# Two group-normalised self-attention layers over eight images, with split-precision matmuls

A Trainium2 kernel in raw Bass, and a series of changes to it. Each change is traced through the code, then its result is given.

The kernel first scales the key weights, splits every weight chunk into a high and a low part through `probs` and `probs_t`, and stores the parts to `split` in DRAM. It then runs 16 images in one loop, eight per layer: group normalisation, projections, attention over 8 heads of 64 channels, output projection and residual. sp moves data, pe multiplies and transposes into PSUM, act forms high parts and exponentials, dve forms low parts, maxima and sums, and pool normalises and applies scales. Every buffer is a fixed tensor reused from image to image, some with two to four slots. Only semaphores order the engines, and most of their targets grow with the loop index.

## The inputs

The reference program's inputs, by name, type and shape:

~~~text
x: float32 [8, 512, 32, 32]
L0_conv_norm_w: float32 [512]
L0_conv_norm_b: float32 [512]
L0_conv_qkv_w: float32 [1536, 512]
L0_conv_qkv_b: float32 [1536]
L0_conv_proj_w: float32 [512, 512]
L0_conv_proj_b: float32 [512]
L1_conv_gn_scale: float32 [512]
L1_conv_gn_bias: float32 [512]
L1_conv_wq: float32 [512, 512]
L1_conv_bq: float32 [512]
L1_conv_wk: float32 [512, 512]
L1_conv_bk: float32 [512]
L1_conv_wv: float32 [512, 512]
L1_conv_bv: float32 [512]
L1_conv_wp: float32 [512, 512]
L1_conv_bp: float32 [512]
~~~

## The kernel

This version passes the check below.

~~~python
from contextlib import ExitStack
import concourse.bass as bass
from concourse import mybir
F32 = mybir.dt.float32
F32R = mybir.dt.float32r
ALU = mybir.AluOpType
ACT = mybir.ActivationFunctionType
AX = mybir.AxisListType
P = 128
LAYERS, B, C, T = 2, 8, 512, 1024
N = LAYERS * B
HEADS, CH = 8, 64
GROUP = 16
CT = C // P
QT = T // P
G = HEADS * QT
LAG = 3
HALF = 512
NG = G // 4
NP = 2 * CT
KSCALE = 1.0 / 8.0
EPS = 1e-5
UNITS = HEADS + 2 * CT
CHUNKS = UNITS // 2
RES = 3
RES_PER = [len(range(s, NP, RES)) for s in range(RES)]
QK_PIECES = {0: (0, 0, 6), 1: (0, 6, 12), 3: (1, 0, 4), 4: (1, 4, 8), 5: (1, 8, 12)}
TERMS = ((0, 0), (0, 1), (1, 0))
def attention_blocks(nc, x, weights, params, gn_params, consts, hidden, split, out):
    ctx = ExitStack()
    with ctx:
        def sb(name, shape, dt=F32):
            return ctx.enter_context(nc.sbuf_tensor(name, shape, dt))
        def sem(name):
            return ctx.enter_context(nc.semaphore(name))
        wqk = sb("wqk", [P, HEADS, 2, CT, P], F32R)
        wvp = sb("wvp", [P, CT, 2, HALF], F32R)
        xin = sb("xin", [P, 2, T])
        xn = sb("xn", [P, 2, CT, T], F32R)
        va = sb("va", [P, CT + 1, 2 * T], F32R)
        q_hl = sb("q_hl", [P, 2, T], F32R)
        q_lh = sb("q_lh", [P, 2, T], F32R)
        k_lh = sb("k_lh", [P, 2, T], F32R)
        probs = sb("probs", [P, LAG, T])
        probs_t = sb("probs_t", [P, 2, QT, HALF], F32R)
        head_out = sb("head_out", [P, HALF])
        res = sb("res", [P, RES, HALF])
        cst = sb("cst", [P, 2, P])
        par = sb("par", [P, 20])
        qk_bias = sb("qk_bias", [P, HEADS])
        k_scale = sb("k_scale", [P, 1])
        gn_par = sb("gn_par", [P, 2 * CT])
        neg_max = sb("neg_max", [P, 4])
        row_sum = sb("row_sum", [P, 4])
        row_inv = sb("row_inv", [P, 4])
        bn_part = sb("bn_part", [P, 2, 2, 6])
        bn_mv = sb("bn_mv", [P, 2, 2])
        g_mean = sb("g_mean", [P, 2])
        g_dev = sb("g_dev", [P, 2])
        g_sq = sb("g_sq", [P, 2])
        g_spread = sb("g_spread", [P, 2])
        g_var = sb("g_var", [P, 2])
        minus_half = sb("minus_half", [P, 2])
        g_rstd = sb("g_rstd", [P, 2])
        g_scale = sb("g_scale", [P, 2])
        g_ms = sb("g_ms", [P, 2])
        g_shift = sb("g_shift", [P, 2])
        ident = cst[:, 0, :]
        gmat = cst[:, 1, :]
        ps_s = ctx.enter_context(nc.psum_tensor("ps_s", [P, 4, HALF], F32))
        ps_t = ctx.enter_context(nc.psum_tensor("ps_t", [P, 2, HALF], F32))
        ps_pv = ctx.enter_context(nc.psum_tensor("ps_pv", [P, HALF], F32))
        ps_qk = ctx.enter_context(nc.psum_tensor("ps_qk", [P, HALF], F32))
        v_view = va[:, 1:CT + 1, :].rearrange("p r (h t c) -> p (r h) t c", h=2, t=QT)
        a_view = va[:, 0:CT, :].rearrange("p r (w t) -> p r w t", w=2)
        s_const = sem("s_const")
        s_par = sem("s_par")
        s_gnpar = sem("s_gnpar")
        s_kscale = sem("s_kscale")
        s_qkbias = sem("s_qkbias")
        s_chunk = [sem("s_chunk0"), sem("s_chunk1")]
        s_kscaled = sem("s_kscaled")
        s_whigh = sem("s_whigh")
        s_wlow = sem("s_wlow")
        s_wstored = [sem("s_wstored0"), sem("s_wstored1")]
        s_wqk = sem("s_wqk")
        s_wvp = [sem(f"s_wvp{i}") for i in range(CT)]
        s_x = sem("s_x")
        s_stats = sem("s_stats")
        s_gmean = sem("s_gmean")
        s_spread = sem("s_spread")
        s_gspread = sem("s_gspread")
        s_gvar = sem("s_gvar")
        s_shift = sem("s_shift")
        s_applied = sem("s_applied")
        s_xhigh = sem("s_xhigh")
        s_xlow = sem("s_xlow")
        s_dve = sem("s_dve")
        s_pool = sem("s_pool")
        s_qk = sem("s_qk")
        s_qkhigh = sem("s_qkhigh")
        s_qklow = sem("s_qklow")
        s_swap = [sem("s_swap0"), sem("s_swap1")]
        s_v = sem("s_v")
        s_vhigh = sem("s_vhigh")
        s_vlow = sem("s_vlow")
        s_score = sem("s_score")
        s_max = sem("s_max")
        s_exp = sem("s_exp")
        s_inv = sem("s_inv")
        s_norm = sem("s_norm")
        s_trans = sem("s_trans")
        s_phigh = sem("s_phigh")
        s_plow = sem("s_plow")
        s_pv = sem("s_pv")
        s_olow = sem("s_olow")
        s_osum = sem("s_osum")
        s_ohigh = sem("s_ohigh")
        s_o = sem("s_o")
        s_proj = sem("s_proj")
        s_y = sem("s_y")
        s_res = [sem(f"s_res{i}") for i in range(RES)]
        s_out = [sem(f"s_out{i}") for i in range(RES)]
        def image(t, b):
            return t[b].rearrange("(ct p) n -> p ct n", p=P)
        def wait_apart(eng, *waits):
            for _, value in waits:
                if not isinstance(value, int):
                    eng.compute_val(value)
            eng.wait_ge(s_const, 16)
            for semaphore, value in waits:
                eng.wait_ge(semaphore, value)
        block = ctx.enter_context(nc.Block())
        @block.sync
        def _(sp):
            def swap_q(n, h):
                sp.wait_ge(s_qklow, 16 * n + 2 * h + 2)
                s = h % 2
                sp.dma_start(q_lh[0:CH, s, :].bitcast(F32), q_hl[CH:P, s, :].bitcast(F32)).then_inc(s_swap[s], 16)
                sp.dma_start(q_lh[CH:P, s, :].bitcast(F32), q_hl[0:CH, s, :].bitcast(F32)).then_inc(s_swap[s], 16)
            def load_x(pair, m, x_free):
                dst = xin[:, :, :]
                wait_apart(sp, (s_xlow, x_free))
                with sp.If(m < B):
                    sp.dma_start(dst, image(x, m % B)[:, 2 * pair:2 * pair + 2, :]).then_inc(s_x, 16)
                with sp.Else():
                    sp.dma_start(dst, image(hidden, m % B)[:, 2 * pair:2 * pair + 2, :]).then_inc(s_x, 16)
            def load_unit(dst, layer, unit, s):
                sp.dma_start(dst, split[layer, unit]).then_inc(s, 16)
            sp.dma_start(xin[:, :, :], image(x, 0)[:, 0:2, :]).then_inc(s_x, 16)
            sp.dma_start(gn_par[:, :], gn_params[0]).then_inc(s_gnpar, 16)
            sp.dma_start(par[:, :], params[0]).then_inc(s_par, 16)
            sp.dma_start(cst[:, :, :], consts).then_inc(s_const, 16)
            with sp.Fori(0, LAYERS) as l:
                for c in range(2):
                    sp.dma_start(probs[:, c, :], weights[l, c]).then_inc(s_chunk[c], 16)
                for c in range(CHUNKS):
                    sp.wait_ge(s_wlow, CHUNKS * l + c + 1)
                    for w in range(2):
                        sp.dma_start(split[l, 2 * c:2 * c + 2, :, w * HALF:(w + 1) * HALF].rearrange("u p n -> p u n"),
                                     probs_t[:, w, 2 * (c % 2):2 * (c % 2) + 2, :].bitcast(F32))\
                            .then_inc(s_wstored[c % 2], 16)
                    if c + 2 < CHUNKS:
                        sp.dma_start(probs[:, c % 2, :], weights[l, c + 2]).then_inc(s_chunk[c % 2], 16)
                wait_apart(sp, *((s_wstored[s], 16 * CHUNKS * (l + 1)) for s in range(2)))
            for h in range(HEADS):
                load_unit(wqk[:, h].rearrange("p w c n -> p (w c n)").bitcast(F32), 0, h, s_wqk)
            for ct in range(CT):
                load_unit(wvp[:, ct].rearrange("p w n -> p (w n)").bitcast(F32), 0, HEADS + ct, s_wvp[ct])
            sp.wait_ge(s_xlow, 2)
            sp.dma_start(xin[:, :, :], image(x, 0)[:, 2:4, :]).then_inc(s_x, 16)
            with sp.Fori(0, N) as n:
                layer = n // B
                swap_q(n, 0)
                sp.wait_ge(s_v, QT * n + QT)
                for o in range(CT):
                    load_unit(wvp[:, o].rearrange("p w n -> p (w n)").bitcast(F32), layer, HEADS + CT + o, s_wvp[o])
                sp.wait_ge(s_xlow, CT * n + CT)
                nxt = (n + 1) // B % LAYERS
                sp.dma_start(gn_par[:, :], gn_params[nxt]).then_inc(s_gnpar, 16)
                load_x(0, n + 1, CT * n + CT)
                def load_res(j):
                    o, k, s = j % CT, j // CT, j % RES
                    src = slice(k * HALF, (k + 1) * HALF)
                    if j >= RES:
                        wait_apart(sp, (s_out[s], 16 * (RES_PER[s] * n + j // RES)))
                    with sp.If(n < B):
                        sp.dma_start(res[:, s, :], image(x, n % B)[:, o, src]).then_inc(s_res[s], 16)
                    with sp.Else():
                        sp.dma_start(res[:, s, :], image(hidden, n % B)[:, o, src]).then_inc(s_res[s], 16)
                def store_res(j):
                    o, k, s = j % CT, j // CT, j % RES
                    dst = slice(k * HALF, (k + 1) * HALF)
                    wait_apart(sp, (s_y, NP * n + j + 1))
                    with sp.If(n < B):
                        sp.dma_start(image(hidden, n % B)[:, o, dst], res[:, s, :]).then_inc(s_out[s], 16)
                    with sp.Else():
                        sp.dma_start(image(out, n % B)[:, o, dst], res[:, s, :]).then_inc(s_out[s], 16)
                for h in range(1, HEADS):
                    swap_q(n, h)
                    if h == 1:
                        for j in range(RES):
                            load_res(j)
                wait_apart(sp, (s_qk, 2 * HEADS * n + 2 * HEADS))
                with sp.If(n % B == B - 1):
                    for h in range(HEADS):
                        load_unit(wqk[:, h].rearrange("p w c n -> p (w c n)").bitcast(F32), nxt, h, s_wqk)
                load_x(1, n + 1, CT * n + CT + 2)
                for j in range(NP):
                    store_res(j)
                    if j >= CT:
                        ct = j - CT
                        load_unit(wvp[:, ct].rearrange("p w n -> p (w n)").bitcast(F32), nxt, HEADS + ct, s_wvp[ct])
                    if 1 <= j and j + 2 < NP:
                        load_res(j + 2)
                sp.dma_start(par[:, :], params[nxt]).then_inc(s_par, 16)
                wait_apart(sp, *((s_out[s], 16 * RES_PER[s] * (n + 1)) for s in range(RES)))
            sp.wait_ge(s_par, 16 * (N + 1))
            sp.wait_ge(s_wqk, 16 * HEADS * (LAYERS + 1))
            for ct in range(CT):
                sp.wait_ge(s_wvp[ct], 16 * (2 * N + 1))
            sp.wait_ge(s_x, 16 * 2 * (N + 1))
        @block.gpsimd
        def _(pool):
            PER_GN = 6
            def gn_coeffs(m, pair):
                base = PER_GN * m
                c = 3 * pair
                w = gn_par[:, 2 * pair:2 * pair + 2]
                b = gn_par[:, CT + 2 * pair:CT + 2 * pair + 2]
                pool.wait_ge(s_gnpar, 16 * m + 16)
                pool.wait_ge(s_gvar, 2 * m + pair + 1)
                nc.gpsimd.tensor_tensor(g_rstd[:, :], g_var[:, :], minus_half[:, :], ALU.pow).then_inc(s_pool, 1)
                pool.wait_ge(s_pool, base + c + 1)
                nc.gpsimd.tensor_tensor(g_scale[:, :], g_rstd[:, :], w, ALU.mult).then_inc(s_pool, 1)
                pool.wait_ge(s_pool, base + c + 2)
                nc.gpsimd.tensor_tensor(g_ms[:, :], g_mean[:, :], g_scale[:, :], ALU.mult).then_inc(s_pool, 1)
                pool.wait_ge(s_pool, base + c + 3)
                nc.gpsimd.tensor_tensor(g_shift[:, :], b, g_ms[:, :], ALU.subtract).then_inc(s_shift, 1)
                wait_apart(pool, (s_shift, 2 * m + pair + 1))
                for i in range(2):
                    nc.gpsimd.tensor_scalar(xin[:, i, :], xin[:, i, :], g_scale[:, i:i + 1], g_shift[:, i:i + 1],
                                            ALU.mult, ALU.add).then_inc(s_applied, 1)
            def gn_low(m, pair, i):
                ct = 2 * pair + i
                pool.wait_ge(s_xhigh, CT * m + ct + 1)
                nc.gpsimd.tensor_tensor(xn[:, 1, ct, :], xin[:, i, :], xn[:, 0, ct, :].bitcast(F32),
                                        ALU.subtract).then_inc(s_xlow, 1)
            pool.wait_ge(s_kscale, 3)
            with pool.Fori(0, LAYERS) as l:
                for c in range(HEADS // 2):
                    wait_apart(pool, (s_chunk[c % 2], 16 * (CHUNKS // 2 * l + c // 2 + 1)))
                    k_part = probs[:, c % 2, :].rearrange("p (u n) -> p u n", n=P)[:, :, CH:P]
                    nc.gpsimd.tensor_scalar(k_part, k_part, KSCALE, 1.0, ALU.mult, ALU.mult).then_inc(s_kscaled, 1)
            for pair in range(2):
                gn_coeffs(0, pair)
                for i in range(2):
                    gn_low(0, pair, i)
            with pool.Fori(0, N) as n:
                wait_apart(pool, (s_par, 16 * n + 16))
                nc.gpsimd.tensor_scalar(qk_bias[:, :], par[:, 0:HEADS], k_scale[:, 0:1], 1.0,
                                        ALU.mult, ALU.mult).then_inc(s_qkbias, 1)
                def normalise(g):
                    s = g % LAG
                    wait_apart(pool, (s_inv, G * n + g + 1))
                    nc.gpsimd.tensor_scalar(probs[:, s, :], probs[:, s, :], row_inv[:, g % 4:g % 4 + 1], 1.0,
                                            ALU.mult, ALU.mult).then_inc(s_norm, 1)
                def split_out(k, before, count):
                    h = k // 2
                    r = slice(CH * (h % 2), CH * (h % 2) + CH)
                    cols = slice(HALF * (k % 2), HALF * (k % 2) + HALF)
                    wait_apart(pool, (before, count), (s_osum, NG * n + k + 1))
                    nc.gpsimd.tensor_scalar(a_view[r, h // 2, 0, cols], head_out[r, :], 1.0, 1.0,
                                            ALU.mult, ALU.mult).then_inc(s_ohigh, 1)
                    pool.wait_ge(s_ohigh, NG * n + k + 1)
                    nc.gpsimd.tensor_tensor(a_view[r, h // 2, 1, cols], head_out[r, :],
                                            a_view[r, h // 2, 0, cols].bitcast(F32), ALU.subtract).then_inc(s_o, 1)
                    pool.wait_ge(s_o, NG * n + k + 1)
                for g in range(G + LAG):
                    if 1 <= g <= G:
                        normalise(g - 1)
                    if g >= 7 and g % 4 == 3:
                        split_out((g - 7) // 4, s_norm, G * n + g)
                    if g == 57:
                        gn_coeffs(n + 1, 0)
                    if g in (59, 60):
                        gn_low(n + 1, 0, g - 59)
                    if g == 64:
                        gn_coeffs(n + 1, 1)
                    if g in (65, 66):
                        gn_low(n + 1, 1, g - 65)
                split_out(NG - 1, s_xlow, CT * n + 2 * CT)
        @block.scalar
        def _(act):
            def gn_high(m, ct):
                act.wait_ge(s_applied, CT * m + ct + 1)
                nc.scalar.activation(xn[:, 0, ct, :], xin[:, ct % 2, :], ACT.Copy).then_inc(s_xhigh, 1)
            with act.Fori(0, LAYERS) as l:
                for c in range(CHUNKS):
                    s = c % 2
                    act.wait_ge(s_chunk[s], 16 * (CHUNKS // 2 * l + c // 2 + 1))
                    if c < HEADS // 2:
                        act.wait_ge(s_kscaled, HEADS // 2 * l + c + 1)
                    if c >= 2:
                        act.wait_ge(s_wstored[s], 32 * (CHUNKS // 2 * l + c // 2))
                    nc.scalar.activation(probs_t[:, 0, 2 * s:2 * s + 2, :],
                                         probs[:, s, :].rearrange("p (u n) -> p u n", u=2), ACT.Copy).then_inc(s_whigh, 1)
            for ct in range(CT):
                gn_high(0, ct)
            with act.Fori(0, N) as n:
                def qk_high(i):
                    h, k = i // 2, i % 2
                    cols = slice(HALF * k, HALF * k + HALF)
                    act.wait_ge(s_qk, 16 * n + i + 1)
                    if i == 0:
                        act.wait_ge(s_qkbias, n + 1)
                    nc.scalar.activation(q_hl[0:CH, h % 2, cols], ps_qk[0:CH, :], ACT.Identity,
                                         bias=qk_bias[0:CH, h:h + 1])
                    nc.scalar.activation(k_lh[CH:P, h % 2, cols], ps_qk[CH:P, :], ACT.Identity,
                                         bias=qk_bias[CH:P, h:h + 1]).then_inc(s_qkhigh, 1)
                def v_high(t):
                    act.wait_ge(s_v, QT * n + t + 1)
                    nc.scalar.activation(v_view[:, :, t, 0:CH], ps_s[:, t % 4, :].rearrange("p (h c) -> p h c", h=HEADS),
                                         ACT.Copy).then_inc(s_vhigh, 1)
                def exp(g):
                    b = 2 * (g % 2)
                    act.wait_ge(s_max, G * n + g + 1)
                    nc.scalar.activation(probs[:, g % LAG, :].rearrange("p (b n) -> p b n", b=2), ps_s[:, b:b + 2, :],
                                         ACT.Exp, bias=neg_max[:, g % 4:g % 4 + 1],
                                         accum_out=row_sum[:, g % 4:g % 4 + 1]).then_inc(s_exp, 1)
                def probs_high(g, b):
                    act.wait_ge(s_trans, 2 * G * n + 2 * g + b + 1)
                    if g % 4 == 0 and b == 0 and g:
                        act.wait_ge(s_pv, NG * n + g // 4)
                    q = P * (g % 4)
                    nc.scalar.activation(probs_t[:, 0, 4 * b:4 * b + 4, q:q + P],
                                         ps_t[:, b, :].rearrange("p (k q) -> p k q", k=4), ACT.Copy).then_inc(s_phigh, 1)
                def out_low_half(k):
                    act.wait_ge(s_pv, NG * n + k + 1)
                    if k:
                        act.wait_ge(s_o, NG * n + k)
                    nc.scalar.activation(head_out[0:CH, :], ps_pv[CH:P, :], ACT.Copy).then_inc(s_olow, 1)
                qk_high(0)
                v_high(0)
                v_high(1)
                qk_high(1)
                for t in range(2, QT):
                    v_high(t)
                for g in range(G + LAG):
                    qt = g % QT
                    if g >= 7 and g % 4 == 3:
                        out_low_half((g - 7) // 4)
                    if g >= LAG:
                        probs_high(g - LAG, 0)
                        probs_high(g - LAG, 1)
                    if 1 <= g <= G:
                        exp(g - 1)
                    if g < G - QT and qt == 2:
                        qk_high(2 * (g // QT + 1))
                    if g < G - QT and qt == 6:
                        qk_high(2 * (g // QT + 1) + 1)
                    if g in (58, 59):
                        gn_high(n + 1, g - 58)
                    if g == 65:
                        gn_high(n + 1, 2)
                        gn_high(n + 1, 3)
                out_low_half(NG - 1)
        @block.vector
        def _(dve):
            PER_GN = 8
            nc.vector.memset(minus_half[:, :], -0.5).then_inc(s_kscale, 1)
            nc.vector.memset(k_scale[0:CH, :], 1.0).then_inc(s_kscale, 1)
            nc.vector.memset(k_scale[CH:P, :], KSCALE).then_inc(s_kscale, 1)
            def gn_stats(m, pair):
                c = PER_GN * m + 4 * pair
                dve.wait_ge(s_x, 16 * (2 * m + pair + 1))
                for i in range(2):
                    for k in range(2):
                        last = nc.vector.bn_stats(bn_part[:, i, k, :], xin[:, i, HALF * k:HALF * k + HALF])
                last.then_inc(s_dve, 1)
                wait_apart(dve, (s_dve, c + 1))
                for i in range(2):
                    last = nc.vector.bn_aggr(bn_mv[:, i, :], bn_part[:, i, :, :].rearrange("p k s -> p (k s)"))
                last.then_inc(s_stats, 1)
            def gn_spread(m, pair):
                c = PER_GN * m + 4 * pair
                dve.wait_ge(s_gmean, 2 * m + pair + 1)
                dve.wait_ge(s_stats, 2 * m + pair + 1)
                nc.vector.tensor_copy(g_mean[:, :], ps_qk[:, 0:2]).then_inc(s_dve, 1)
                dve.wait_ge(s_dve, c + 2)
                nc.vector.tensor_tensor(g_dev[:, :], bn_mv[:, :, 0], g_mean[:, :], ALU.subtract).then_inc(s_dve, 1)
                dve.wait_ge(s_dve, c + 3)
                nc.vector.tensor_tensor(g_sq[:, :], g_dev[:, :], g_dev[:, :], ALU.mult).then_inc(s_dve, 1)
                dve.wait_ge(s_dve, c + 4)
                nc.vector.tensor_tensor(g_spread[:, :], g_sq[:, :], bn_mv[:, :, 1], ALU.add).then_inc(s_spread, 1)
            def gn_var(m, pair):
                c = PER_GN * m + 4 * pair
                dve.wait_ge(s_gspread, 2 * m + pair + 1)
                nc.vector.tensor_scalar(g_var[:, :], ps_qk[:, 8:10], EPS, None, ALU.add).then_inc(s_gvar, 1)
            with dve.Fori(0, LAYERS) as l:
                for c in range(CHUNKS):
                    s = c % 2
                    dve.wait_ge(s_whigh, CHUNKS * l + c + 1)
                    src = probs[:, s, :].rearrange("p (u n) -> p u n", u=2)
                    nc.vector.tensor_tensor(probs_t[:, 1, 2 * s:2 * s + 2, :], src,
                                            probs_t[:, 0, 2 * s:2 * s + 2, :].bitcast(F32), ALU.subtract).then_inc(s_wlow, 1)
            for pair in range(2):
                gn_stats(0, pair)
                gn_spread(0, pair)
                gn_var(0, pair)
            with dve.Fori(0, N) as n:
                def qk_low(i):
                    h, k = i // 2, i % 2
                    cols = slice(HALF * k, HALF * k + HALF)
                    dve.wait_ge(s_qkhigh, 16 * n + i + 1)
                    nc.vector.scalar_tensor_tensor(q_hl[CH:P, h % 2, cols], ps_qk[0:CH, :], qk_bias[0:CH, h:h + 1],
                                                   q_hl[0:CH, h % 2, cols].bitcast(F32), ALU.add, ALU.subtract)
                    nc.vector.scalar_tensor_tensor(k_lh[0:CH, h % 2, cols], ps_qk[CH:P, :], qk_bias[CH:P, h:h + 1],
                                                   k_lh[CH:P, h % 2, cols].bitcast(F32),
                                                   ALU.add, ALU.subtract).then_inc(s_qklow, 1)
                def v_low(t):
                    dve.wait_ge(s_vhigh, QT * n + t + 1)
                    nc.vector.tensor_tensor(v_view[:, :, t, CH:P], ps_s[:, t % 4, :].rearrange("p (h c) -> p h c", h=HEADS),
                                            v_view[:, :, t, 0:CH].bitcast(F32), ALU.subtract).then_inc(s_vlow, 1)
                def row_max(g):
                    b = 2 * (g % 2)
                    dve.wait_ge(s_score, G * n + g + 1)
                    nc.vector.reduce_max(neg_max[:, g % 4:g % 4 + 1], ps_s[:, b:b + 2, :], AX.XY,
                                         negate=True).then_inc(s_max, 1)
                def row_inverse(g):
                    dve.wait_ge(s_exp, G * n + g + 1)
                    nc.vector.reciprocal(row_inv[:, g % 4:g % 4 + 1], row_sum[:, g % 4:g % 4 + 1]).then_inc(s_inv, 1)
                def probs_low(g, b):
                    dve.wait_ge(s_phigh, 2 * G * n + 2 * g + b + 1)
                    q = P * (g % 4)
                    nc.vector.tensor_tensor(probs_t[:, 1, 4 * b:4 * b + 4, q:q + P],
                                            ps_t[:, b, :].rearrange("p (k q) -> p k q", k=4),
                                            probs_t[:, 0, 4 * b:4 * b + 4, q:q + P].bitcast(F32),
                                            ALU.subtract).then_inc(s_plow, 1)
                def out_sum(k):
                    h = k // 2
                    r = slice(CH * (h % 2), CH * (h % 2) + CH)
                    dve.wait_ge(s_olow, NG * n + k + 1)
                    nc.vector.scalar_tensor_tensor(head_out[r, :], ps_pv[0:CH, :], par[0:CH, HEADS + h:HEADS + h + 1],
                                                   head_out[0:CH, :], ALU.add, ALU.add).then_inc(s_osum, 1)
                def add_residual(j):
                    o, s = j % CT, j % RES
                    dve.wait_ge(s_proj, NP * n + j + 1)
                    dve.wait_ge(s_res[s], 16 * (RES_PER[s] * n + j // RES + 1))
                    nc.vector.scalar_tensor_tensor(res[:, s, :], ps_s[:, j % 4, :], par[:, 2 * HEADS + o:2 * HEADS + o + 1],
                                                   res[:, s, :], ALU.add, ALU.add).then_inc(s_y, 1)
                qk_low(0)
                v_low(0)
                v_low(1)
                qk_low(1)
                for t in range(2, QT):
                    v_low(t)
                for g in range(G + LAG):
                    qt = g % QT
                    if g >= 7 and g % 4 == 3:
                        out_sum((g - 7) // 4)
                    if g == 56:
                        gn_spread(n + 1, 0)
                    if g == 57:
                        gn_var(n + 1, 0)
                    if g == 63:
                        gn_spread(n + 1, 1)
                    if g == 64:
                        gn_var(n + 1, 1)
                    if g >= LAG:
                        probs_low(g - LAG, 0)
                        probs_low(g - LAG, 1)
                    if g < G:
                        row_max(g)
                    if 1 <= g <= G:
                        row_inverse(g - 1)
                    if g < G - QT and qt == 2:
                        qk_low(2 * (g // QT + 1))
                    if g < G - QT and qt == 6:
                        qk_low(2 * (g // QT + 1) + 1)
                    if g == 50:
                        gn_stats(n + 1, 0)
                    if g == 61:
                        gn_stats(n + 1, 1)
                    if g > G:
                        add_residual(g - G - 1)
                add_residual(2)
                out_sum(NG - 1)
                for j in range(3, NP):
                    add_residual(j)
        @block.tensor
        def _(pe):
            def group_mean(m, pair):
                pe.wait_ge(s_stats, 2 * m + pair + 1)
                nc.tensor.matmul(ps_qk[:, 0:2], gmat, bn_mv[:, :, 0], start=True, stop=True).then_inc(s_gmean, 1)
            def group_spread(m, pair):
                pe.wait_ge(s_spread, 2 * m + pair + 1)
                nc.tensor.matmul(ps_qk[:, 8:10], gmat, g_spread[:, :], start=True, stop=True).then_inc(s_gspread, 1)
            pe.wait_ge(s_const, 16)
            for pair in range(2):
                if pair:
                    pe.wait_ge(s_gvar, pair)
                group_mean(0, pair)
                group_spread(0, pair)
            with pe.Fori(0, N) as n:
                def project_qk(i, lo, hi):
                    h, k = i // 2, i % 2
                    if lo == 0 and i > 0:
                        pe.wait_ge(s_qklow, 16 * n + i)
                    for j in range(lo, hi):
                        w, v = TERMS[j // CT]
                        last = nc.tensor.matmul(ps_qk[:, :], wqk[:, h, w, j % CT, :], xn[:, v, j % CT, HALF * k:HALF * k + HALF],
                                                start=j == 0, stop=j == 3 * CT - 1)
                    if hi == 3 * CT:
                        last.then_inc(s_qk, 1)
                def project_v(t):
                    if t == 0:
                        pe.wait_ge(s_par, 16 * n + 16)
                    if t >= 4:
                        pe.wait_ge(s_vlow, QT * n + t - 3)
                    if t == 0:
                        for ct in range(CT):
                            pe.wait_ge(s_wvp[ct], 16 * (2 * n + 1))
                    for j in range(3 * CT):
                        w, v = TERMS[j // CT]
                        last = nc.tensor.matmul(ps_s[:, t % 4, :], xn[:, v, j % CT, P * t:P * t + P], wvp[:, j % CT, w, :],
                                                start=j == 0, stop=j == 3 * CT - 1)
                    last.then_inc(s_v, 1)
                def scores(g):
                    h, qt, b = g // QT, g % QT, 2 * (g % 2)
                    s = h % 2
                    if qt == 0:
                        pe.wait_ge(s_qklow, 16 * n + 2 * h + 2)
                        pe.wait_ge(s_swap[s], 32 * (HEADS // 2 * n + h // 2 + 1))
                    if g < 2:
                        pe.wait_ge(s_vlow, QT * n + 6 + 2 * g)
                    else:
                        pe.wait_ge(s_exp, G * n + g - 1)
                    for q, first in ((q_hl, True), (q_lh, False)):
                        for k in range(2):
                            last = nc.tensor.matmul(ps_s[:, b + k, :], q[:, s, P * qt:P * qt + P],
                                                    k_lh[:, s, HALF * k:HALF * k + HALF], start=first, stop=not first)
                    last.then_inc(s_score, 1)
                def transpose(g):
                    pe.wait_ge(s_norm, G * n + g + 1)
                    for b in range(2):
                        if g:
                            pe.wait_ge(s_plow, 2 * G * n + 2 * g + b - 1)
                        for k in range(4):
                            c = 4 * b + k
                            last = nc.tensor.transpose(ps_t[:, b, P * k:P * k + P], probs[:, g % LAG, P * c:P * c + P], ident)
                        last.then_inc(s_trans, 1)
                def probs_v(k):
                    h = k // 2
                    if k == 0:
                        pe.wait_ge(s_vlow, QT * n + QT)
                    pe.wait_ge(s_plow, 2 * G * n + 8 * k + 8)
                    if k:
                        pe.wait_ge(s_osum, NG * n + k)
                    for kt in range(QT):
                        for w in range(2):
                            last = nc.tensor.matmul(ps_pv[:, :], v_view[:, h, kt, :], probs_t[:, w, kt, :],
                                                    start=kt == 0 and w == 0, stop=kt == QT - 1 and w == 1)
                    last.then_inc(s_pv, 1)
                def project_out(j):
                    o, k = j % CT, j // CT
                    if j < 4:
                        if j in (0, 2):
                            pe.wait_ge(s_exp, G * n + G - 1 + j // 2)
                        pe.wait_ge(s_wvp[o], 16 * (2 * n + 2))
                    else:
                        pe.wait_ge(s_y, NP * n + j - 3)
                    pe.wait_ge(s_o, NG * n + NG - 1 + k)
                    for i in range(3 * CT):
                        w, v = TERMS[i // CT]
                        ct = i % CT
                        last = nc.tensor.matmul(ps_s[:, j % 4, :], wvp[:, o, w, P * ct:P * ct + P],
                                                a_view[:, ct, v, HALF * k:HALF * k + HALF], start=i == 0, stop=i == 3 * CT - 1)
                    last.then_inc(s_proj, 1)
                pe.wait_ge(s_xlow, CT * n + CT)
                pe.wait_ge(s_wqk, 16 * HEADS * (n // B + 1))
                project_qk(0, 0, 3 * CT)
                project_v(0)
                project_v(1)
                project_qk(1, 0, 3 * CT)
                for t in range(2, QT):
                    project_v(t)
                for g in range(G + LAG):
                    qt, h = g % QT, g // QT
                    if g >= LAG:
                        transpose(g - LAG)
                    if g < G:
                        scores(g)
                    if h < HEADS - 1 and qt in QK_PIECES:
                        k, lo, hi = QK_PIECES[qt]
                        project_qk(2 * (h + 1) + k, lo, hi)
                    if g >= G:
                        project_out(g - G)
                    if g >= 6 and g % 4 == 2:
                        probs_v((g - 6) // 4)
                    if g == 55:
                        pe.wait_ge(s_qklow, 16 * n + 16)
                        group_mean(n + 1, 0)
                    if g == 56:
                        group_spread(n + 1, 0)
                    if g == 62:
                        group_mean(n + 1, 1)
                    if g == 63:
                        group_spread(n + 1, 1)
                for j in range(3, NP):
                    project_out(j)
def kernel(x, L0_conv_norm_w, L0_conv_norm_b, L0_conv_qkv_w, L0_conv_qkv_b, L0_conv_proj_w, L0_conv_proj_b,
           L1_conv_gn_scale, L1_conv_gn_bias, L1_conv_wq, L1_conv_bq, L1_conv_wk, L1_conv_bk, L1_conv_wv, L1_conv_bv,
           L1_conv_wp, L1_conv_bp):
    import numpy as np
    import concourse.bacc as bacc
    from concourse.bass_utils import run_bass_kernel_spmd
    w0 = np.asarray(L0_conv_qkv_w).reshape(HEADS, 3, CH, C)
    b0 = np.asarray(L0_conv_qkv_b).reshape(HEADS, 3, CH)
    layers = [
        (w0[:, 0], w0[:, 1], w0[:, 2], L0_conv_proj_w, b0[:, 0], b0[:, 1], b0[:, 2], L0_conv_proj_b,
         L0_conv_norm_w, L0_conv_norm_b),
        tuple(np.asarray(a).reshape(HEADS, CH, C) for a in (L1_conv_wq, L1_conv_wk, L1_conv_wv)) + (L1_conv_wp,)
        + tuple(np.asarray(a).reshape(HEADS, CH) for a in (L1_conv_bq, L1_conv_bk, L1_conv_bv)) + (L1_conv_bp,
         L1_conv_gn_scale, L1_conv_gn_bias),
    ]
    weights, params, gn_params = [], [], []
    for wq, wk, wv, wp, bq, bk, bv, bp, gw, gb in layers:
        qk = np.concatenate([wq, wk], axis=1).reshape(HEADS, P, CT, P).transpose(0, 3, 2, 1).reshape(HEADS, P, HALF)
        v = np.asarray(wv).reshape(C, CT, P).transpose(1, 2, 0)
        p = np.asarray(wp).reshape(CT, P, CT, P).transpose(0, 3, 2, 1).reshape(CT, P, HALF)
        units = np.concatenate([qk, v, p], axis=0)
        weights.append(units.reshape(CHUNKS, 2, P, HALF).transpose(0, 2, 1, 3).reshape(CHUNKS, P, 2 * HALF))
        par = np.zeros((P, 20), np.float32)
        par[:, 0:HEADS] = np.concatenate([bq, bk], axis=1).T
        par[0:CH, HEADS:2 * HEADS] = np.asarray(bv).T
        par[:, 2 * HEADS:] = np.asarray(bp).reshape(CT, P).T
        params.append(par)
        gn_params.append(np.concatenate([np.asarray(gw).reshape(CT, P).T, np.asarray(gb).reshape(CT, P).T], axis=1))
    consts = np.stack([np.eye(P), np.kron(np.eye(P // GROUP), np.full((GROUP, GROUP), 1.0 / GROUP))], axis=1)
    arrays = {
        "x": np.ascontiguousarray(np.asarray(x).reshape(B, C, T)),
        "weights": np.ascontiguousarray(np.stack(weights)),
        "params": np.ascontiguousarray(np.stack(params)),
        "gn_params": np.ascontiguousarray(np.stack(gn_params)),
        "consts": np.ascontiguousarray(consts.astype(np.float32)),
    }
    nc = bacc.Bacc("TRN2", target_bir_lowering=False, num_devices=1)
    ins = [nc.dram_tensor(name, a.shape, F32, kind="ExternalInput").ap() for name, a in arrays.items()]
    hidden = nc.dram_tensor("hidden", (B, C, T), F32, kind="Internal").ap()
    split = nc.dram_tensor("split", (LAYERS, UNITS, P, 2 * HALF), F32, kind="Internal").ap()
    out = nc.dram_tensor("out", (B, C, T), F32, kind="ExternalOutput").ap()
    attention_blocks(nc, *ins, hidden, split, out)
    r = run_bass_kernel_spmd(nc, [arrays], core_ids=[0])
    return r.results[0]["out"].reshape(B, C, 32, 32)
~~~

## The check

Each version is built for the chip and then run in the instruction-level simulator with its race detector on. The run must end, and the outputs must be finite and agree with the reference within bounds. A version can fail by a data race (a PSUM bank conflict among them), a semaphore race, a deadlock, NaN or inf, wrong values, a read of memory that it has not written, or a refusal by the build. The simulator fills memory that was never written with NaN and refuses most reads of bytes that still belong to an earlier tile.

## Change 1, to the kernel above

~~~diff
--- before.py
+++ after.py
@@ -162,7 +162,8 @@
                             .then_inc(s_wstored[c % 2], 16)
                     if c + 2 < CHUNKS:
                         sp.dma_start(probs[:, c % 2, :], weights[l, c + 2]).then_inc(s_chunk[c % 2], 16)
-                wait_apart(sp, *((s_wstored[s], 16 * CHUNKS * (l + 1)) for s in range(2)))
+            for s in range(2):
+                sp.wait_ge(s_wstored[s], 16 * CHUNKS * LAYERS)
             for h in range(HEADS):
                 load_unit(wqk[:, h].rearrange("p w c n -> p (w c n)").bitcast(F32), 0, h, s_wqk)
             for ct in range(CT):
@@ -171,6 +172,8 @@
             sp.dma_start(xin[:, :, :], image(x, 0)[:, 2:4, :]).then_inc(s_x, 16)
             with sp.Fori(0, N) as n:
                 layer = n // B
+                sp.wait_ge(s_y, NP * n)
+                sp.dma_start(par[:, :], params[layer]).then_inc(s_par, 16)
                 swap_q(n, 0)
                 sp.wait_ge(s_v, QT * n + QT)
                 for o in range(CT):
~~~

The change moves the s_wstored wait from the end of each layer's weight loop to after both layers, and adds an s_y wait and a par load at the top of each image. Two things are to be checked: whether a layer's stores have finished reading probs_t before act writes chunks 0 and 1 of the next, and whether each s_par count stands for the par load its readers need.

At l = 1 `act` skips its `s_wstored` wait for c below 2, so chunks 0 and 1 are held by `s_chunk[s]` at 80. sp issues the loads that bring 80 after the layer-0 stores of chunks 6 and 7, on the same queue, and with 128 partitions both kinds use all 16 DMA engines. The Trainium skill's page "DMA: Bandwidth & Descriptors" states that when a later descriptor of an engine's queue completes, an earlier one has finished reading. At 80 the stores have therefore read `probs_t`, and this place holds.

`par` now has three load sites: before the weight loop, at each image's top and at its end. At n = 0 `sp.wait_ge(s_y, NP * n)` asks for 0, so the second load holds for nobody. Pool waits for `s_par` at 16, which the first load alone supplies, and reads `par[:, 0:HEADS]` while the load that makes 32 may be writing: a data race. Image 0's two loads carry equal bytes, but nine loads make 144 by the end of image 3, and image 8 asks only for 144, so pool can take layer 0's biases there.

Verdict: it fails with a data race.

Result: the version failed with a data race.

~~~text
RaceCondition: Single-core race (core 0)
READ(par) without proper synchronization with prior op WRITE(par) that updates s_par to 32, but this READ only waited on s_par >= 16. The prior op is SDMA packets on HWDGE queue of SP (qSPDynamicHW) engines 0,1,2,3,4,5,6,7,8,9,10,11,12,13,14,15 (#65 on engine 0).
Prior Instruction I-239 :  SP DMACopy out=[dt.float32@par_set:[[20, 128], [1, 20]], R64[SP_bcreg0_lo:SP_bcreg0_hi]] in=[dt.float32@params_set:R[SP_tmp_237][[20, 128], [1, 20]], R64[SP_bcreg0_lo:SP_bcreg0_hi]] queue=qSPDynamicHW mode=Copy oob_is_err=True cce_op=AluOpType.bypass single_packet=False ant_dge_precooked=True  update:S[s_par]+=16
[cut]
~~~

## Change 2, to the kernel above

~~~diff
--- before.py
+++ after.py
@@ -544,8 +544,7 @@
                 def transpose(g):
                     pe.wait_ge(s_norm, G * n + g + 1)
                     for b in range(2):
-                        if g:
-                            pe.wait_ge(s_plow, 2 * G * n + 2 * g + b - 1)
+                        pe.wait_ge(s_plow, 2 * G * n + (2 * g + b - 1 if g else 0))
                         for k in range(4):
                             c = 4 * b + k
                             last = nc.tensor.transpose(ps_t[:, b, P * k:P * k + P], probs[:, g % LAG, P * c:P * c + P], ident)
@@ -555,8 +554,7 @@
                     if k == 0:
                         pe.wait_ge(s_vlow, QT * n + QT)
                     pe.wait_ge(s_plow, 2 * G * n + 8 * k + 8)
-                    if k:
-                        pe.wait_ge(s_osum, NG * n + k)
+                    pe.wait_ge(s_osum, NG * n + k)
                     for kt in range(QT):
                         for w in range(2):
                             last = nc.tensor.matmul(ps_pv[:, :], v_view[:, h, kt, :], probs_t[:, w, kt, :],
~~~

The change makes the s_plow wait in transpose and the s_osum wait in probs_v unconditional, so that g = 0 and k = 0 wait for counts carried over from earlier images. Two things are to be checked: whether s_plow reaches 2 * G * n without work that pe issues after transpose(0), and whether s_osum reaches NG * n without work that pe issues after probs_v(0).

`probs_low` adds 1 to `s_plow` for each of 64 groups and two banks, 128 an image, so the new target at g = 0 is 128n for both banks, and 0 in image 0. `probs_v(15)`, issued at g = 66, waits in image n - 1 for 128(n - 1) + 8 * 15 + 8 = 128n. Pe passes that wait before it reaches `transpose(0)` of image n, so the count is already there. For g above 0 the expression gives the earlier values.

`out_sum` adds 1 to `s_osum` for each of 16 values of k, and k = 0 now asks for 16n. `project_out(4)` of image n - 1 waits for `s_o` at 16(n - 1) + 15 + 1 = 16n. The last of these increments comes from `split_out(15)`, which pool starts only after `s_osum` reaches 16n. Pe issues `project_out(4)` before `probs_v(0)` of image n, so this count has also been reached.

Neither wait depends on anything that pe issues behind it, and no existing order is removed.

Verdict: it passes the check.

Result: the version passed the check.

## Change 3, to the kernel above

~~~diff
--- before.py
+++ after.py
@@ -149,10 +149,10 @@
                 sp.dma_start(dst, split[layer, unit]).then_inc(s, 16)
             sp.dma_start(xin[:, :, :], image(x, 0)[:, 0:2, :]).then_inc(s_x, 16)
             sp.dma_start(gn_par[:, :], gn_params[0]).then_inc(s_gnpar, 16)
-            sp.dma_start(par[:, :], params[0]).then_inc(s_par, 16)
             sp.dma_start(cst[:, :, :], consts).then_inc(s_const, 16)
             with sp.Fori(0, LAYERS) as l:
                 for c in range(2):
+                    sp.wait_ge(s_wlow, CHUNKS * l)
                     sp.dma_start(probs[:, c, :], weights[l, c]).then_inc(s_chunk[c], 16)
                 for c in range(CHUNKS):
                     sp.wait_ge(s_wlow, CHUNKS * l + c + 1)
@@ -162,7 +162,8 @@
                             .then_inc(s_wstored[c % 2], 16)
                     if c + 2 < CHUNKS:
                         sp.dma_start(probs[:, c % 2, :], weights[l, c + 2]).then_inc(s_chunk[c % 2], 16)
-                wait_apart(sp, *((s_wstored[s], 16 * CHUNKS * (l + 1)) for s in range(2)))
+            for s in range(2):
+                sp.wait_ge(s_wstored[s], 16 * CHUNKS * LAYERS)
             for h in range(HEADS):
                 load_unit(wqk[:, h].rearrange("p w c n -> p (w c n)").bitcast(F32), 0, h, s_wqk)
             for ct in range(CT):
~~~

The change drops the par load before the weight loop, adds an s_wlow wait before each layer's first probs loads, and moves the s_wstored wait after both layers. Two things are to be checked: whether the stores from probs_t are complete before act overwrites its slots in the second layer, and whether s_par reaches 16 for the first image's waits in pool and project_v.

At l = 1 the added `s_wlow` wait asks for 8, which sp already waited for at chunk 7 of layer 0. `act` skips `s_wstored` at c = 0 and 1 and holds on `s_chunk[s]` at 80. Those loads follow the layer-0 stores on sp's queue, and all have 128 partitions, so all 16 engines take part. By the Trainium skill's page "DMA: Bandwidth & Descriptors", completion of a later descriptor on an engine's queue means that the earlier one has finished reading. The slots of `probs_t` are free at 80.

The one load of `par` left is `sp.dma_start(par[:, :], params[nxt])`, near the end of an image. In image 0 sp first meets `swap_q(n, 0)`, which needs `s_qklow` at 2 and finds 0. dve's `qk_low(0)` would add to it but waits for `s_qkhigh` at 1. act's `qk_high(0)` would supply that but waits for `s_qkbias` at 1. Pool would supply that but waits for `s_par` at 16, which is 0, and the load behind `swap_q(n, 0)` is its only source. The circle is closed; `project_v(0)` on pe waits for the same 16.

Verdict: it deadlocks.

Result: the version deadlocked.

~~~text
DeadlockException: Deadlock detected!
simulate(): machine quiescent with 10 timeline(s) still parked — deadlock:
  Core 0: SP waits for DVE, DVE waits for ACT, ACT waits for PL, PL waits for SP.
  The program has branches, so an instruction said to be still to come may never run.
  Core 0: SP is stuck at I-236 (DMACopy, kernel.py:139): s_qklow (Sem131) is 0 and must be >= 2. DVE I-2564 (TensorScalarPtr, kernel.py:419) would add 1, but comes 1 instruction after I-2563, where DVE is stuck; 15 more instructions would add to it.
  Core 0: DVE is stuck at I-2563 (TensorScalarPtr, kernel.py:417): s_qkhigh (Sem130) is 0 and must be >= 1. ACT I-1503 (Activation, kernel.py:320) would add 1, but comes 1 instruction after I-1502, where ACT is stuck; 15 more instructions would add to it.
[cut]
~~~

## Change 4, to the kernel above

~~~diff
--- before.py
+++ after.py
@@ -182,8 +182,7 @@
                 def load_res(j):
                     o, k, s = j % CT, j // CT, j % RES
                     src = slice(k * HALF, (k + 1) * HALF)
-                    if j >= RES:
-                        wait_apart(sp, (s_out[s], 16 * (RES_PER[s] * n + j // RES)))
+                    wait_apart(sp, (s_out[s], 16 * (RES_PER[s] * n + j // RES)))
                     with sp.If(n < B):
                         sp.dma_start(res[:, s, :], image(x, n % B)[:, o, src]).then_inc(s_res[s], 16)
                     with sp.Else():
~~~

The change makes load_res wait on s_out for every j, where before only j at or above RES waited. Two things are to be checked: whether the s_out[s] count for each j equals the stores already issued from res[:, s, :], and whether those stores can complete without anything that sp issues after the waiting load_res.

Eight pieces share three slots of `res`: slot 0 takes j = 0, 3, 6, slot 1 takes 1, 4, 7 and slot 2 takes 2, 5, so `RES_PER` is 3, 3, 2. Each `store_res(j)` adds 16 to `s_out[s]`. For j below 3, `j // RES` is 0, and the new targets are 48n, 48n and 32n. These are all stores of images 0 to n - 1 from the slot, and no store of image n has been issued yet. For j from 3 to 7 the targets are unchanged.

The three new waits stand at `h == 1` of image n. Sp closes image n - 1 with `wait_apart(sp, *((s_out[s], 16 * RES_PER[s] * (n + 1)) for s in range(RES)))`, whose values there are also 48n, 48n and 32n. Sp has therefore passed these counts before it asks for them again, and in image 0 they are 0. The stores behind them were issued in images 0 to n - 1. `wait_apart` also asks for `s_const` at 16, which sp already waited for in the weight loop. Nothing behind the new waits is needed to meet them.

Verdict: it passes the check.

Result: the version passed the check.

## Change 5, on top of change 2

~~~diff
--- before.py
+++ after.py
@@ -149,10 +149,10 @@
                 sp.dma_start(dst, split[layer, unit]).then_inc(s, 16)
             sp.dma_start(xin[:, :, :], image(x, 0)[:, 0:2, :]).then_inc(s_x, 16)
             sp.dma_start(gn_par[:, :], gn_params[0]).then_inc(s_gnpar, 16)
-            sp.dma_start(par[:, :], params[0]).then_inc(s_par, 16)
             sp.dma_start(cst[:, :, :], consts).then_inc(s_const, 16)
             with sp.Fori(0, LAYERS) as l:
                 for c in range(2):
+                    sp.wait_ge(s_wlow, CHUNKS * l)
                     sp.dma_start(probs[:, c, :], weights[l, c]).then_inc(s_chunk[c], 16)
                 for c in range(CHUNKS):
                     sp.wait_ge(s_wlow, CHUNKS * l + c + 1)
@@ -162,7 +162,8 @@
                             .then_inc(s_wstored[c % 2], 16)
                     if c + 2 < CHUNKS:
                         sp.dma_start(probs[:, c % 2, :], weights[l, c + 2]).then_inc(s_chunk[c % 2], 16)
-                wait_apart(sp, *((s_wstored[s], 16 * CHUNKS * (l + 1)) for s in range(2)))
+            for s in range(2):
+                sp.wait_ge(s_wstored[s], 16 * CHUNKS * LAYERS)
             for h in range(HEADS):
                 load_unit(wqk[:, h].rearrange("p w c n -> p (w c n)").bitcast(F32), 0, h, s_wqk)
             for ct in range(CT):
@@ -171,6 +172,8 @@
             sp.dma_start(xin[:, :, :], image(x, 0)[:, 2:4, :]).then_inc(s_x, 16)
             with sp.Fori(0, N) as n:
                 layer = n // B
+                sp.wait_ge(s_y, NP * n)
+                sp.dma_start(par[:, :], params[layer]).then_inc(s_par, 16)
                 swap_q(n, 0)
                 sp.wait_ge(s_v, QT * n + QT)
                 for o in range(CT):
@@ -182,8 +185,7 @@
                 def load_res(j):
                     o, k, s = j % CT, j // CT, j % RES
                     src = slice(k * HALF, (k + 1) * HALF)
-                    if j >= RES:
-                        wait_apart(sp, (s_out[s], 16 * (RES_PER[s] * n + j // RES)))
+                    wait_apart(sp, (s_out[s], 16 * (RES_PER[s] * n + j // RES)))
                     with sp.If(n < B):
                         sp.dma_start(res[:, s, :], image(x, n % B)[:, o, src]).then_inc(s_res[s], 16)
                     with sp.Else():
@@ -213,9 +215,9 @@
                         load_unit(wvp[:, ct].rearrange("p w n -> p (w n)").bitcast(F32), nxt, HEADS + ct, s_wvp[ct])
                     if 1 <= j and j + 2 < NP:
                         load_res(j + 2)
-                sp.dma_start(par[:, :], params[nxt]).then_inc(s_par, 16)
-                wait_apart(sp, *((s_out[s], 16 * RES_PER[s] * (n + 1)) for s in range(RES)))
-            sp.wait_ge(s_par, 16 * (N + 1))
+            for s in range(RES):
+                sp.wait_ge(s_out[s], 16 * RES_PER[s] * N)
+            sp.wait_ge(s_par, 16 * N)
             sp.wait_ge(s_wqk, 16 * HEADS * (LAYERS + 1))
             for ct in range(CT):
                 sp.wait_ge(s_wvp[ct], 16 * (2 * N + 1))
@@ -301,8 +303,7 @@
                     act.wait_ge(s_chunk[s], 16 * (CHUNKS // 2 * l + c // 2 + 1))
                     if c < HEADS // 2:
                         act.wait_ge(s_kscaled, HEADS // 2 * l + c + 1)
-                    if c >= 2:
-                        act.wait_ge(s_wstored[s], 32 * (CHUNKS // 2 * l + c // 2))
+                    act.wait_ge(s_wstored[s], 32 * (CHUNKS // 2 * l + c // 2))
                     nc.scalar.activation(probs_t[:, 0, 2 * s:2 * s + 2, :],
                                          probs[:, s, :].rearrange("p (u n) -> p u n", u=2), ACT.Copy).then_inc(s_whigh, 1)
             for ct in range(CT):
@@ -330,15 +331,14 @@
                                          accum_out=row_sum[:, g % 4:g % 4 + 1]).then_inc(s_exp, 1)
                 def probs_high(g, b):
                     act.wait_ge(s_trans, 2 * G * n + 2 * g + b + 1)
-                    if g % 4 == 0 and b == 0 and g:
+                    if g % 4 == 0 and b == 0:
                         act.wait_ge(s_pv, NG * n + g // 4)
                     q = P * (g % 4)
                     nc.scalar.activation(probs_t[:, 0, 4 * b:4 * b + 4, q:q + P],
                                          ps_t[:, b, :].rearrange("p (k q) -> p k q", k=4), ACT.Copy).then_inc(s_phigh, 1)
                 def out_low_half(k):
                     act.wait_ge(s_pv, NG * n + k + 1)
-                    if k:
-                        act.wait_ge(s_o, NG * n + k)
+                    act.wait_ge(s_o, NG * n + k)
                     nc.scalar.activation(head_out[0:CH, :], ps_pv[CH:P, :], ACT.Copy).then_inc(s_olow, 1)
                 qk_high(0)
                 v_high(0)
@@ -505,7 +505,7 @@
             with pe.Fori(0, N) as n:
                 def project_qk(i, lo, hi):
                     h, k = i // 2, i % 2
-                    if lo == 0 and i > 0:
+                    if lo == 0:
                         pe.wait_ge(s_qklow, 16 * n + i)
                     for j in range(lo, hi):
                         w, v = TERMS[j // CT]
@@ -514,9 +514,9 @@
                     if hi == 3 * CT:
                         last.then_inc(s_qk, 1)
                 def project_v(t):
-                    if t == 0:
-                        pe.wait_ge(s_par, 16 * n + 16)
-                    if t >= 4:
+                    if t < 4:
+                        pe.wait_ge(s_y, NP * n)
+                    else:
                         pe.wait_ge(s_vlow, QT * n + t - 3)
                     if t == 0:
                         for ct in range(CT):
~~~

The change moves the par load to each image's top behind s_y, replaces end-of-layer and end-of-image waits with waits at the point of reuse, and makes several conditional waits unconditional. Two things are to be checked: whether all readers of par in one image finish before the next load of par, and whether the s_wstored counts protect probs_t in chunks 0 and 1 of each layer.

`par` is read by pool for `qk_bias`, by `out_sum` and by `add_residual`. The load for image n follows `s_y` at 8n, which counts all eight `add_residual` of image n - 1. `add_residual(4)` waits for `project_out(4)`, which waited for `s_o` at 16n, and pool gives that only after `s_osum` at 16n, so all `out_sum` have read. Pool's own read precedes `s_qkbias`, on which `qk_high(0)` and so that image's scores depend. The load makes `s_par` 16n + 16, pool's target, and stands before `swap_q(n, 0)`; sp already saw 8n in `store_res(7)`.

Each slot of `probs_t` has four chunks a layer and two stores of 16 per chunk, 128 in all. At c = 0 and 1 act asks for 0 in layer 0 and 128 in layer 1. Sp issues those stores before layer 1's loads, so the count arrives.

The other first-index waits ask for earlier images' totals: `s_pv`, `s_o` and `s_qklow` at 16n, `s_y` at 8n, `s_out` at 48n, 48n, 32n. All of that work is issued in earlier images. The `s_out` waits of image n + 1 also cover image n's stores to `hidden`, which `load_x` first reads in image n + 7.

Verdict: it passes the check.

Result: the version passed the check.

## Change 6, on top of change 5

~~~diff
--- before.py
+++ after.py
@@ -514,9 +514,9 @@
                     if hi == 3 * CT:
                         last.then_inc(s_qk, 1)
                 def project_v(t):
-                    if t < 4:
-                        pe.wait_ge(s_y, NP * n)
-                    else:
+                    if t == 0:
+                        pe.wait_ge(s_par, 16 * n + 16)
+                    if t >= 4:
                         pe.wait_ge(s_vlow, QT * n + t - 3)
                     if t == 0:
                         for ct in range(CT):
~~~

The change replaces the s_y wait that project_v makes for t below 4 with a single s_par wait at t = 0. Two things are to be checked: whether s_par at 16 * n + 16 implies that add_residual has finished reading all four ps_s banks for the previous image, and whether sp can issue that par load without waiting on work behind project_v(0).

`s_par` gains 16 only from the load at the top of each image, so 16n + 16 needs all n + 1 loads to have landed. Load n is issued after `sp.wait_ge(s_y, NP * n)`, and 8n counts every `add_residual` of images 0 to n - 1. The last four, j = 4 to 7, read banks 0 to 3 of `ps_s`, the banks that `project_v(0)` to `project_v(3)` overwrite. The wait at t = 0 stands ahead of all four on pe's stream, so one wait covers the four banks.

Before load n, sp has finished its part of image n - 1, whose last wait on dve is `store_res(7)` for `s_y` at 8n. That count comes from `add_residual(7)`, which needs `project_out(7)` and the residual piece that sp loaded after `store_res(5)`. Pe issues `project_out(7)` of image n - 1 before `project_v(0)` of image n. The load itself stands before `swap_q(n, 0)`, so it waits for nothing of image n. At n = 0 the `s_y` target is 0, and the load follows only the prologue, which needs no `project_v`.

Verdict: it passes the check.

Result: the version passed the check.

## Change 7, on top of change 5

~~~diff
--- before.py
+++ after.py
@@ -544,7 +544,8 @@
                 def transpose(g):
                     pe.wait_ge(s_norm, G * n + g + 1)
                     for b in range(2):
-                        pe.wait_ge(s_plow, 2 * G * n + (2 * g + b - 1 if g else 0))
+                        if g:
+                            pe.wait_ge(s_plow, 2 * G * n + 2 * g + b - 1)
                         for k in range(4):
                             c = 4 * b + k
                             last = nc.tensor.transpose(ps_t[:, b, P * k:P * k + P], probs[:, g % LAG, P * c:P * c + P], ident)
@@ -554,7 +555,8 @@
                     if k == 0:
                         pe.wait_ge(s_vlow, QT * n + QT)
                     pe.wait_ge(s_plow, 2 * G * n + 8 * k + 8)
-                    pe.wait_ge(s_osum, NG * n + k)
+                    if k:
+                        pe.wait_ge(s_osum, NG * n + k)
                     for kt in range(QT):
                         for w in range(2):
                             last = nc.tensor.matmul(ps_pv[:, :], v_view[:, h, kt, :], probs_t[:, w, kt, :],
~~~

The change makes the s_plow wait in transpose skip g = 0 and the s_osum wait in probs_v skip k = 0. Two things are to be checked: whether the s_norm wait orders transpose(0) after the previous image's last probs_low reads of ps_t, and whether the remaining waits order probs_v(0) after out_sum(NG - 1) has read ps_pv.

`transpose(0)` of image n keeps its wait for `s_norm` at 64n + 1. That count comes from `normalise(0)`, which needs `s_inv` from `row_inverse(0)`, then `exp(0)`, then `scores(0)` of image n, and pe issues those scores after `probs_v(15)` of image n - 1. `probs_v(15)` waited for `s_plow` at 128(n - 1) + 8 * 15 + 8 = 128n, which is every `probs_low` through image n - 1. Both banks of `ps_t` have been read before pe reaches `transpose(0)`, and in image 0 there is no earlier reader.

`probs_v(0)` writes `ps_pv`, last read by `out_low_half(15)` and `out_sum(15)` of image n - 1. `out_sum(15)` waits for `s_olow` at 16n, so act's read precedes it, and it brings `s_osum` to 16n. Pool's `split_out(15)` waits for that 16n and then brings `s_o` to 16n. Pe's `project_out(4)` of image n - 1 waits for `s_o` at 16(n - 1) + 15 + 1 = 16n. Pe issues `probs_v(0)` of image n after it, so both reads of `ps_pv` are over.

Verdict: it passes the check.

Result: the version passed the check.
